# A change to a kernel

A Trainium2 kernel in raw Bass. Each change is traced through the code before it is run; then its result is given, and at the end why.

## The inputs

From the reference program:

~~~python
kernel_name = 'mk_xattn_ffn_d2_seqx_r4_4afe63'
~~~

The reference program's inputs, by name, type and shape:

~~~text
x: float32 [16, 128, 512]
ctx_1024: float32 [16, 128, 256]
fside_BxSx2_0: float32 [16, 128, 2]
L0_xattn_Wq: float32 [512, 2048]
L0_xattn_Wk: float32 [256, 2048]
L0_xattn_Wv: float32 [256, 2048]
L0_xattn_Wo: float32 [2048, 512]
L0_xattn_gq: float32 [128]
L0_xattn_gk: float32 [128]
L0_ffn_W1: float32 [1024, 512]
L0_ffn_b1: float32 [1024]
L0_ffn_W2: float32 [1024, 1024]
L0_ffn_b2: float32 [1024]
L0_ffn_W3: float32 [512, 1024]
L0_ffn_b3: float32 [512]
L1_xattn_Wq: float32 [512, 512]
L1_xattn_Wkv: float32 [256, 1024]
L1_xattn_Wout: float32 [512, 512]
L1_xattn_bout: float32 [512]
L1_ffn_W_q: float32 [512, 128]
L1_ffn_keys: float32 [2, 64, 64]
L1_ffn_down_embed: float32 [1024, 512]
L1_ffn_up_embed: float32 [1024, 512]
L1_ffn_gate_w: float32 [512, 2048]
L1_ffn_up_w: float32 [512, 2048]
L1_ffn_down_w: float32 [2048, 512]
~~~

## The kernel

This version passes the check below. Parts that the changes do not touch are left out, as marked.

~~~python
from contextlib import ExitStack
import concourse.bass as bass
from concourse import mybir
ALU = mybir.AluOpType
ACT = mybir.ActivationFunctionType
AX = mybir.AxisListType
F32 = mybir.dt.float32
F32R = mybir.dt.float32r
I32 = mybir.dt.int32
U32 = mybir.dt.uint32
P = 128
T = 2048
NB = 16
DM = 512
KD = DM // P
# ... lines 16 to 21 left out
def spots_of(start, text):
    words = text.split()
    out, at = {}, int(1024 * start)
    for name, kb in zip(words[::2], words[1::2]):
        out[name] = at
        at += int(1024 * float(kb))
    return out
# ... lines 29 to 41 left out
        last = dve.scalar_tensor_tensor(out, t_a, 1.5, out, ALU.add, ALU.mult)
# ... lines 43 to 55 left out
def l0_attention(place, sem, bank, ident, ident_in, x, ctxT, wq, wk, wv, wo, gq, gk, x1):
    H, D, HALF, G = 16, 128, 8, 4
# ... lines 58 to 60 left out
    spots = spots_of(0, """wq0_hi 8 wq0_lo 8 wq1_hi 8 wq1_lo 8 wk0_hi 4 wk0_lo 4 wk1_hi 4 wk1_lo 4 wv0_hi 4 wv0_lo 4
# ... lines 62 to 67 left out
    def sb(name, shape, dtype):
        return place(name, shape, dtype, spots[name])
# ... lines 70 to 110 left out
    S = {n: sem("a_" + n) for n in names}
    def at(n, s):
        return S[n], s + 1
    def there(s):
        return not isinstance(s, int) or 0 <= s < STEPS
# ... lines 116 to 123 left out
              "wo1": later_tiles(12)},
# ... lines 125 to 137 left out
    def split_hi(act, n, h):
# ... lines 139 to 141 left out
        act.activation(home(n, 0), staged(n, h), ACT.Copy).then_inc(S[f"{n}_hi"], 1)
# ... lines 143 to 160 left out
    def sync(sp, ahead):
# ... lines 162 to 170 left out
        def load_ctx(s):
# ... lines 172 to 174 left out
            sp.dma_start(ctx_in[:], ctxT[:, :, bass.ds(row, P)]).then_inc(S["ctx_loaded"], 16)
        def store(s):
            row, col = sp.snap((s - NB) * P), sp.snap((s - NB) * DM)
            sp.wait_ge(S["y_added"], s + 1)
            sp.dma_start(x1[bass.ds(row, P), :], xres[:].rearrange("p b d -> p (b d)")[:, bass.ds(col, DM)]).then_inc(S["stored"], 16)
        def step(s, second_half=True, storing=True):
            now = s if isinstance(s, int) else None
            if now == FIRST:
                load_res(0)
                load_ctx(0)
                sp.dma_start(ident[:], ident_in).then_inc(S["ident_loaded"], 16)
# ... lines 186 to 213 left out
    def gpsimd(pool, ahead):
        def fetch(n, h, after=()):
            q, k, v, o = (w[h].rearrange("(k p) w -> p k w", p=P) for w in (wq, wk, wv, wo))
            src = {"wq0": q[:, :, 0:G * D], "wq1": q[:, :, G * D:W], "wv": v, "wk": k, "wo0": o[:, 0:G], "wo1": o[:, G:2 * G]}[n]
# ... lines 218 to 235 left out
        def step(s, roots=False):
            now = s if isinstance(s, int) else None
            if now == FIRST:
                for n in ("wq0", "wk", "wq1", "wv", "wo0", "wo1"):
                    fetch(n, 0)
                for i, value in enumerate((D * EPS, -0.5, EPS)):
# ... lines 242 to 264 left out
            if now == NB - 1:
                fetch("wo0", 1, after=[("wk0", 2), ("wk1", 2)])
                fetch("wo1", 1, after=[("wq1", 2)])
        all_steps(pool, step, roots=True)
    def tensor(pe, ahead):
        def turn(out_bank, src, what):
            for j in range(4):
                t = pe.transpose(bank[out_bank][:, j * P:(j + 1) * P], src[:, j * P:(j + 1) * P], ident[:])
            t.then_inc(S[what], 1)
        def turn_x(s):
# ... lines 275 to 277 left out
            turn(2, xn, "xT_turned")
        def queries(s, g):
            if g == 0:
                pe.wait_ge(*at("xT_lo", s))
            new_weights(pe, s, f"wq{g}")
            pairs = [((xTp[0][:, k, :], xTp[1][:, k, :]), (wqp[g][0][:, k, :], wqp[g][1][:, k, :])) for k in range(KD)]
            product(pe, bank[(7, 3)[g]][:], pairs).then_inc(S[f"q_made{g}"], 1)
        def keys(s, g):
# ... lines 286 to 300 left out
        def turn_q(s, g):
            if g == 0:
                pe.wait_ge(*at("q_copied0", s))
            elif there(s - 1):
                pe.wait_ge(*at("y_added", s - 1))
            turn((1, 0)[g], q_sb[g], f"q_turned{g}")
        def turn_k(s, g):
            pe.wait_ge(*at(f"k_normed{g}", s))
            if g == 1:
                pe.wait_ge(*at("exped0", s))
            elif there(s - 1):
                pe.wait_ge(*at("oT_lo1", s - 1))
            turn((6, 1)[g], k_sb[g], f"k_turned{g}")
# ... lines 314 to 321 left out
        def turn_p(s, g):
# ... lines 323 to 325 left out
            turn((0, 3)[g], flat(prob[g]), f"p_turned{g}")
        def mix(s, g):
# ... lines 328 to 333 left out
            mm.then_inc(S[f"mixed{g}"], 1)
        def output(s, g):
            pe.wait_ge(*at(f"oT_lo{g}", s))
            new_weights(pe, s, f"wo{g}")
# ... lines 338 to 340 left out
        def step(s):
            now = s if isinstance(s, int) else None
            if there(s):
                keys(s, 0)
# ... lines 345 to 351 left out
            if there(s):
                keys(s, 1)
# ... lines 354 to 396 left out
    def scalar(act, ahead):
        def split_xT(s):
# ... lines 399 to 401 left out
            act.activation(flat(xTp[0]), bank[2][:], ACT.Copy).then_inc(S["xT_hi"], 1)
        def split_ctx(s):
            act.wait_ge(S["ctx_loaded"], 16 * (s + 1))
            if there(s - 1):
                act.wait_ge(*at("v_made1", s - 1))
            act.activation(ctxp[0][:], ctx_in[:], ACT.Copy).then_inc(S["ctx_hi"], 1)
        def square_q(s, g):
            act.wait_ge(*at(f"q_copied{g}", s))
            for j in range(G):
                a = act.activation(junk[g][:, j, :], q_sb[g][:, j * D:(j + 1) * D], ACT.Square, accum_out=ssq[g][:, 0, j:j + 1])
            a.then_inc(S[f"q_squared{g}"], 1)
        def square_k(s, g):
            act.wait_ge(*at(f"k_made{g}", s))
            for j in range(G):
                a = act.activation(junk[g][:, G + j, :], bank[(4, 5)[g]][:, j * D:(j + 1) * D], ACT.Square,
                                   accum_out=ssq[g][:, 1, j:j + 1])
            a.then_inc(S[f"k_squared{g}"], 1)
        def copy_v(s, g):
            act.wait_ge(*at(f"v_made{g}", s))
            act.activation(v_sb[g][:], bank[(6, 3)[g]][:], ACT.Copy).then_inc(S[f"v_copied{g}"], 1)
        def copy_qT(s, g):
            act.wait_ge(*at(f"q_turned{g}", s))
            act.activation(qT_sb[g][:], bank[(1, 0)[g]][:], ACT.Copy).then_inc(S[f"qT_copied{g}"], 1)
# ... lines 425 to 431 left out
        def split_o(s, g):
            act.wait_ge(*at(f"mixed{g}", s))
            act.activation(flat(oTp[g][0]), bank[(0, 6)[g]][:], ACT.Copy).then_inc(S[f"oT_hi{g}"], 1)
        def step(s):
# ... lines 436 to 493 left out
            if now in (0, NB):
                split_hi(act, "wo1", now // NB)
# ... lines 496 to 503 left out
    def vector(dve, ahead):
        chain = [0]
        def then(ins):
            chain[0] = chain[0] + 1
            ins.then_inc(S["s_turn"], 1)
            dve.wait_ge(S["s_turn"], chain[0])
# ... lines 510 to 537 left out
        def norm_k(s, g):
            dve.wait_ge(*at(f"rms_ready{g}", s))
            dve.tensor_tensor(k_sb[g][:].rearrange("p (h d) -> p h d", h=G),
                              bank[(4, 5)[g]][:].rearrange("p (h d) -> p h d", h=G),
                              rms[g][:, 0, G:2 * G].unsqueeze(2).to_broadcast([P, G, D]), ALU.mult
# ... lines 543 to 546 left out
        def maxima(s, g):
            dve.wait_ge(*at(f"scored{g}", s))
            then(dve.tensor_reduce(mx[g][:, 0, :], bank[(1, 3)[g]][:].rearrange("p (h k) -> p h k", h=G),
                                   AX.X, ALU.max))
# ... lines 551 to 560 left out
        def split_o(s, g):
            dve.wait_ge(*at(f"oT_hi{g}", s))
            dve.tensor_tensor(flat(oTp[g][1]), bank[(0, 6)[g]][:], flat(oTp[g][0]), ALU.subtract).then_inc(S[f"oT_lo{g}"], 1)
# ... lines 564 to 567 left out
        def step(s, first_half=False):
# ... lines 569 to 588 left out
            if now == NB + 1:
                split_lo(dve, "wo1", 1)
# ... lines 591 to 652 left out
            if now == FIRST:
                dve.wait_ge(S["g_loaded"], 32)
                then(dve.scalar_tensor_tensor(gqk[:, 2:3], gqk[:, 0:1], float(D) ** 0.5, gqk[:, 1:2], ALU.mult, ALU.mult))
# ... lines 656 to 658 left out
            if now == 0:
                split_lo(dve, "wo1", 0)
        all_steps(dve, step, first_half=True)
    return S, {"sync": sync, "gpsimd": gpsimd, "tensor": tensor, "scalar": scalar, "vector": vector}
def l0_ffn(place, sem, bank, ident, A, x1, w1, b1, w2, b2, w3, b3, x2):
# ... lines 664 to 670 left out
    spots = spots_of(0, "xT_hi 8 xT_lo 8 h1_hi 16 h1_lo 16 " + " ".join(f"w2{n}_hi 4 w2{n}_lo 4" for n in range(6))
                     + " w1_hi 16 w1_lo 16 stage0 4 stage1 4 x_in0 2 x_in1 2 res0 2 res1 2 b3 2 h20_hi 2 h20_lo 2 h21_hi 2")
    spots |= spots_of(152, "w26_hi 4 w26_lo 4 w27_hi 4 w27_lo 4 " + " ".join(f"w3{n}_hi 4 w3{n}_lo 4" for n in range(4))
                      + " relu0 2 relu1 2 h21_lo 2 b12 .0625 bn .03125 mv .03125 root .03125 constants .03125")
    def sb(name, shape, dtype):
        return place("f_" + name, shape, dtype, spots[name])
# ... lines 677 to 694 left out
    names = """x_loaded0 x_loaded1 res_loaded0 res_loaded1 b12_loaded b3_loaded w_first0 w_first1 w_staged0 w_staged1 w_hi w_cut set stats_ready
        eps_added ln_ready xn_ready xT_turned xT_hi xT_lo h_made h_hi relu_ready h_lo y_made bias_added y_added stored0 stored1
        s_turn""".split()
    S = {n: sem("f_" + n) for n in names}
# ... lines 699 to 721 left out
    def fetch(engine, i):
        if i >= 2:
            engine.wait_ge(S["w_cut"], i - 1)
        engine.dma_start(raw(i), source(i)).then_inc(S[f"w_first{i}" if i < 2 else f"w_staged{i % 2}"], 16)
    FREE = {("w2", 0): "v_made0", ("w2", 1): "v_made1", ("w3", 0): "y_added"}
    def split_hi(act, i):
        act.wait_ge(S[f"w_first{i}" if i < 2 else f"w_staged{i % 2}"], 16 * max(1, i // 2))
        if ORDER[i] in FREE:
            act.wait_ge(A[FREE[ORDER[i]]], 2 * NB)
        act.activation(home(i, 0), raw(i), ACT.Copy).then_inc(S["w_hi"], 1)
# ... lines 732 to 745 left out
    def loads_ahead(sp, s):
        if s == AHEAD_FROM:
            sp.wait_ge(A["stored"], 16 * 8)
            fetch(sp, 0)
            fetch(sp, 1)
        if s == AHEAD_FROM + 3:
            sp.wait_ge(A["stored"], 16 * 11)
# ... lines 753 to 761 left out
    def sync(sp, ahead):
        def load_res(c, j, first=False, last=False):
# ... lines 764 to 766 left out
            elif not (first and j < 2):
                sp.wait_ge(S[f"stored{j % 2}"], 16 * (2 * c + j // 2))
            there, _ = kept_there(c, j, last)
            sp.dma_start(kept_in(j, last)[:], x1[bass.ds(row, P), :]).then_inc(there, 16)
        def store(c, j, last=False):
            row = sp.snap((c * TPC + j) * P)
            sp.wait_ge(S["y_added"], tile_of(c, j))
            sp.dma_start(x2[bass.ds(row, P), :], kept_in(j, last)[:]).then_inc(S[f"stored{j % 2}"], 16)
# ... lines 775 to 783 left out
        sp.wait_ge(A["stored"], 16 * NB)
# ... lines 785 to 792 left out
        ahead["loads"](sp)
        for j in range(TPC):
            store(NC - 1, j, last=True)
        for i in range(2):
            sp.wait_ge(S[f"stored{i}"], 16 * 2 * NC)
# ... lines 798 to 820 left out
        def add_bias(c, j, last=False):
# ... lines 822 to 848 left out
    def turn_x(pe, c, j):
# ... lines 850 to 852 left out
        for k in range(KD):
            t = pe.transpose(tile_bank(c, j)[:, k * P:(k + 1) * P], x_in[j % 2][:, k * P:(k + 1) * P], ident[:])
# ... lines 855 to 866 left out
    def tensor(pe, ahead):
# ... lines 868 to 877 left out
        def output(c, m, first):
# ... lines 879 to 883 left out
            elif m == 0:
# ... lines 885 to 907 left out
    def split_x_hi(act, c, j):
        act.wait_ge(S["xT_turned"], tile_of(c, j))
        out = xTp[0][:, :, j * P:(j + 1) * P]
        act.activation(out, tile_bank(c, j).rearrange("p (k t) -> p k t", k=KD), ACT.Copy).then_inc(S["xT_hi"], 1)
    def hidden_hi(act, c, layer, m):
        if isinstance(c, int) and c == 0 and m == 0:
            if layer == 0:
                act.wait_ge(S["b12_loaded"], 32)
            else:
                act.wait_ge(A["stored"], 16 * NB)
# ... lines 918 to 974 left out
        def add_y(c, j, last=False):
# ... lines 976 to 1017 left out
    over = {"hidden_made": hidden_made, "relu_read": relu_read, "outputs_added": outputs_added, "attention_over": attention_over}
    ahead = {"loads": loads_ahead, "gpsimd": gpsimd_ahead, "root": root, "turn_x": turn_x, "hidden1": hidden1, "split_hi": split_hi,
# ... lines 1020 to 1026 stand in the diff
    TWO_PI = (6.28125, 0.0019350051879882812, 3.0199158198e-07)
    ROUND = 1.5 * 2.0 ** 23
    spots = spots_of(0, """xn 2 xT_hi 2 xT_lo 2 ctx_in 1 ctx_hi 1 ctx_lo 1 qk0 2 qk1 2 rotA0 2 sin2 1 qkT0 4 qkT1 4 v 4 wo_hi 8 wo_lo 8
        bo 2 yn0 2 rotA1 2 rotB0 2 rotB1 2 ang 2 roped0 4 roped1 4 x_all 32 wq_hi 8 wq_lo 8 wkv_hi 8 wkv_lo 8 stage 8""")
# ... lines 1031 to 1037 stand in the diff
    def parts(name, shape):
        return sb(name + "_hi", shape, F32R), sb(name + "_lo", shape, F32R)
    wqp, wkvp, wop = parts("wq", [P, KD, DM]), parts("wkv", [P, KC, 2 * DM]), parts("wo", [P, KD, DM])
    stage = sb("stage", [P, 2048], F32)
    xn, bor = (sb(n, [P, DM], F32) for n in ("xn", "bo"))
# ... lines 1043 to 1046 left out
    pos_sb = sb("pos", [P, NB, 2], F32)
    ang = sb("ang", [P, 4, NB * ROT], F32)
    cos2 = sb("cos2", [P, NB, D], F32)
    sin2 = sb("sin2", [P, NB, D], F32)
    cos_now = sb("cos_now", [P, D], F32)
    qk = [sb(f"qk{i}", [P, H, D], F32) for i in range(2)]
    rotA = [sb(f"rotA{i}", [P, H, D], F32) for i in range(2)]
# ... lines 1054 to 1059 stand in the diff
    rden = sb("rden", [P, DM], F32)
    o_sb = sb("o", [P, DM], F32)
    oTp = parts("oT", [P, KD, P])
# ... lines 1063 to 1069 left out
    yT = parts("yT", [P, KD, SHORT * P])
    yT3 = parts("yT3", [P, KD, (NB - SHORT) * P])
    wr_in, wrp = sb("wr_in", [P, KD, P], F32), parts("wr", [P, KD, P])
# ... lines 1073 to 1083 stand in the diff
    TILES = [slice(t, t + 1) for t in range(4)] + [slice(t, t + 4) for t in (4, 8, 12)]
    def free_to_use(engine):
        engine.wait_ge(S["cleared"], 1)
    def at(n, s):
        return S[n], s + 1
    def there(s):
        return not isinstance(s, int) or 0 <= s < NB
# ... lines 1091 to 1100 left out
    def load_x(sp, i):
        tiles = TILES[i]
        sp.dma_start(x_all[:, tiles, :], x2.rearrange("(b p) d -> p b d", p=P)[:, tiles, :]).then_inc(S[f"x_loaded{i}"], 16)
    def load_ctx(sp, s):
# ... lines 1105 to 1107 left out
        sp.dma_start(ctx_in[:], ctxT[:, :, bass.ds(row, P)]).then_inc(S["ctx_loaded"], 16)
    def load_weights(sp, n):
        if n > 0:
            sp.wait_ge(S["w_cut"], n)
        sp.dma_start(stage[:], (wq, wkv, wo)[n].rearrange("(k p) w -> p k w", p=P)).then_inc(S["w_staged"], 16)
    def first_load(sp):
        load_weights(sp, 0)
    def loads_ahead(sp):
        sp.dma_start(pos_sb[:], pos.rearrange("(b p) c -> p b c", p=P)).then_inc(S["pos_loaded"], 16)
        free_to_use(sp)
        over["hidden_made"](sp, 0, 7)
        load_ctx(sp, 0)
        load_weights(sp, 1)
        over["hidden_made"](sp, 1, 2)
# ... lines 1122 to 1124 left out
        over["hidden_made"](sp, 1, 3)
        load_x(sp, 4)
        over["hidden_made"](sp, 1, 4)
        load_x(sp, 5)
        over["hidden_made"](sp, 1, 7)
        sp.dma_start(bor[:], bo).then_inc(S["bo_loaded"], 16)
        load_ctx(sp, 1)
    def sync(sp, ahead):
        def store(s):
# ... lines 1134 to 1139 stand in the diff
            if there(s - 1):
                store(s - 1)
# ... lines 1142 to 1150 stand in the diff
        pool.wait_ge(*at("stats_ready", s))
        pool.tensor_tensor(ln_t[:], mv[:, 1:2], constants[:, 0:1], ALU.add).then_inc(S["ln_eps"], 1)
        pool.wait_ge(*at("ln_eps", s))
# ... lines 1154 to 1157 left out
    def by_cosine(pool, s, i):
        pool.wait_ge(*at(("q_copied", "k_copied")[i], s))
        if there(s - 1):
            pool.wait_ge(*at(f"roped{i}", s - 1))
        pool.wait_ge(*at("cos_here", s))
        pool.tensor_tensor(rotA[i][:], qk[i][:], cos_now[:].unsqueeze(1).to_broadcast([P, H, D]), ALU.mult).then_inc(S[f"rotA{i}"], 1)
    def split_o(pool, s):
        pool.wait_ge(*at("oT_hi", s))
        pool.tensor_tensor(oTp[1][:].rearrange("p k t -> p (k t)"), o_sb[:], oTp[0][:].rearrange("p k t -> p (k t)"),
                           ALU.subtract).then_inc(S["oT_lo"], 1)
# ... lines 1168 to 1174 left out
    def clear_ahead(pool):
        over["attention_over"](pool)
        for numbers in over["semaphores"]:
# ... lines 1178 to 1181 left out
        for i, value in enumerate((0.0, 1.0, 0.0)):
            pool.memset(ones[:, i * D:(i + 1) * D], value).then_inc(S["pads_set"], 1)
    def gpsimd_ahead(pool):
        split_ctx(pool, 0)
        over["hidden_made"](pool, 1, 1)
        pool.memset(roped[0][:], 0.0).then_inc(S["pads_set"], 1)
        pool.memset(roped[1][:], -1.0).then_inc(S["pads_set"], 1)
# ... lines 1189 to 1195 left out
        over["hidden_made"](pool, 1, 7)
        pool.memset(v_sb[:], 0.0).then_inc(S["pads_set"], 1)
    def gpsimd(pool, ahead):
# ... lines 1199 to 1202 left out
        def cut_wr():
            pool.wait_ge(S["w_hi"], 4)
            pool.tensor_tensor(wrp[1][:], wr_in[:], wrp[0][:], ALU.subtract).then_inc(S["w_cut"], 1)
# ... lines 1206 to 1225 left out
        pool.wait_ge(S["bo_loaded"], 16)
# ... lines 1227 to 1229 left out
        pool.wait_ge(*at("shifted1", NB - 1))
# ... lines 1231 to 1234 left out
    def turn(pe, b, src, what):
        for k in range(4):
            t = pe.transpose(bank[b][:, k * P:(k + 1) * P], src[:, k * P:(k + 1) * P], ident[:])
        t.then_inc(S[what], 1)
    def four_tiles(i, f):
        return roped[i][:].rearrange("p h w -> p (h w)")[:, 4 * P * f:4 * P * (f + 1)]
    def project(pe, b, act, kt, wp, cols, what):
        pairs = [((act[0][:, k, :], act[1][:, k, :]), (wp[0][:, k, cols], wp[1][:, k, cols])) for k in range(kt)]
        product(pe, bank[b][:], pairs).then_inc(S[what], 1)
    def x_bank(s):
# ... lines 1245 to 1253 stand in the diff
        pe.wait_ge(*at("xT_lo", s))
        if isinstance(s, int) and s == 0:
            pe.wait_ge(S["w_cut"], 1)
        elif there(s - 3):
            pe.wait_ge(*at("o_ready", s - 3))
        elif s == 2:
            pe.wait_ge(*at("q1_in", 0))
        project(pe, 7, xTp, KD, wqp, slice(0, DM), "q_made")
    def keys(pe, s):
# ... lines 1263 to 1265 left out
        elif there(s - 2):
# ... lines 1267 to 1273 left out
    def turn_q(pe, s, f):
# ... lines 1275 to 1278 left out
        elif there(s + 1):
            pe.wait_ge(*at("q_copied", s + 1))
        turn(pe, (4, 7)[f], four_tiles(0, f), f"q{f}_turned")
    def turn_k(pe, s, f):
# ... lines 1283 to 1285 left out
        elif turned_here(s - 3):
            pe.wait_ge(*at("yT_lo", s - 3))
        turn(pe, (4, 5)[f], four_tiles(1, f), f"k{f}_turned")
    def score(pe, s, f):
        pe.wait_ge(*at(f"q{f}_in", s))
        pe.wait_ge(*at(f"k{f}_in", s))
        if f == 0 and there(s - 1):
            pe.wait_ge(*at("exped1", s - 1))
        for t in range(4):
            for j in range(4):
                rows = slice(PAD * j, PAD * j + D)
# ... lines 1297 to 1309 stand in the diff
            for j in range(4):
                rows = slice(PAD * j, PAD * j + D + 1)
                mm = pe.matmul(bank[j][:, t * P:(t + 1) * P], qkT[1][rows, 4 * f + t, :],
                               qkT[0][rows, 4 * f + t, :], start=True, stop=True)
        mm.then_inc(S[f"shifted{f}"], 1)
    def mix(pe, s):
        pe.wait_ge(*at("v_copied", s))
        for t in range(4):
            for f in range(2):
                for j in range(4):
                    mm = pe.matmul(bank[7][PAD * j:PAD * (j + 1), t * P:(t + 1) * P], v_sb[:, 8 * t + 2 * j + f, :],
                                   probT[f][:, j, t, :], start=f == 0, stop=f == 1)
        mm.then_inc(S["mixed"], 1)
    def sum_up(pe, s):
        pe.wait_ge(*at("exped1", s))
# ... lines 1325 to 1328 left out
        for f in range(2):
            for j in range(4):
                mm = pe.matmul(bank[6][PAD * j:PAD * (j + 1), :], ones[:, D * (1 - f):D * (3 - f)],
                               probT[f][:, j, :, :].rearrange("p t q -> p (t q)"), start=f == 0, stop=f == 1)
        mm.then_inc(S["summed"], 1)
    def output(pe, s):
        pe.wait_ge(*at("oT_lo", s))
# ... lines 1336 to 1342 left out
    def y_bank(t):
        return {13: 4, 14: 7, 15: 7}.get(t, 5) if isinstance(t, int) else 5
# ... lines 1345 to 1353 stand in the diff
            pe.wait_ge(*at("yT_lo", t - 1))
        turn(pe, y_bank(t), yn_of(t), "yT_turned")
    def yT_of(c, part, k):
        return yT[part][:, k, c * TOKENS:(c + 1) * TOKENS] if c < 3 else yT3[part][:, k, :]
    def route_queries(pe, c):
        if c == 0:
            pe.wait_ge(S["w_cut"], 4)
            pe.wait_ge(*at("yT_lo", SHORT))
        if c == 1:
            pe.wait_ge(*at("yT_lo", SHORT + 1))
        if c == 2:
            pe.wait_ge(S["z_ready"], 2)
        if c == 3:
            pe.wait_ge(*at("yT_lo", NB - 1))
        pairs = [((wrp[0][:, k, :], wrp[1][:, k, :]), (yT_of(c, 0, k), yT_of(c, 1, k))) for k in range(KD)]
        product(pe, bank[(5, 4, 5, 1)[c]][:], pairs).then_inc(S["rq_made"], 1)
    def route(pe, g):
        if g == 0:
            pe.wait_ge(S["keys_loaded"], 32)
# ... lines 1373 to 1379 left out
    def tensor_ahead(pe, m):
# ... lines 1381 to 1383 left out
        if m == 4:
            queries(pe, 0)
            keys(pe, 0)
# ... lines 1387 to 1390 left out
        if m == 7:
            over["relu_read"](pe, 6)
            turn_q(pe, 0, 0)
    def tensor(pe, ahead):
        def step(s):
# ... lines 1396 to 1402 stand in the diff
            if there(s + 1):
                turn_q(pe, s + 1, 0)
# ... lines 1405 to 1426 left out
                sum_up(pe, s)
            if there(s + 1):
# ... lines 1429 to 1435 stand in the diff
            if there(s + 3):
                turn_x(pe, s + 3)
        turn_k(pe, 0, 0)
        turn_q(pe, 0, 1)
        over["relu_read"](pe, 7)
        turn_k(pe, 0, 1)
        values(pe, 0)
# ... lines 1443 to 1449 stand in the diff
        ahead["tensor"](pe, 0)
        route_queries(pe, 1)
# ... lines 1452 to 1460 left out
    def ctx_hi(act, s):
        act.wait_ge(S["ctx_loaded"], 16 * (s + 1))
        if there(s - 1):
            act.wait_ge(*at("v_made", s - 1))
        act.activation(ctxp[0][:], ctx_in[:], ACT.Copy).then_inc(S["ctx_hi"], 1)
    def x_hi(act, s):
        act.wait_ge(*at("xT_turned", s))
        act.activation(xTp[0][:].rearrange("p k t -> p (k t)"), bank[x_bank(s)][:], ACT.Copy).then_inc(S["xT_hi"], 1)
    def copy_qk(act, s, i):
        act.wait_ge(*at(("q_made", "k_made")[i], s))
        if there(s - 1):
            act.wait_ge(*at(f"roped{i}", s - 1))
        act.activation(qk[i][:].rearrange("p h d -> p (h d)"), bank[(7, 6)[i]][:], ACT.Copy
                       ).then_inc(S[("q_copied", "k_copied")[i]], 1)
    def copy_v(act, s):
        act.wait_ge(*at("v_made", s))
        if there(s - 1):
            act.wait_ge(*at("mixed", s - 1))
        else:
            act.wait_ge(S["pads_set"], 6)
        own = v_sb[:].rearrange("p h w -> p (h w)").rearrange("p (g u d) -> p g u d", u=4, d=D)[:, :, 0:4:3, :]
        act.activation(own, bank[5][:].rearrange("p (g f d) -> p g f d", f=2, d=D), ACT.Copy
                       ).then_inc(S["v_copied"], 1)
    def turned_in(act, s, i, f):
        what = "qk"[i]
# ... lines 1486 to 1495 stand in the diff
                       ).then_inc(S[f"exped{f}"], 1)
    def o_hi(act, s):
        act.wait_ge(*at("o_ready", s))
        if there(s - 1):
            act.wait_ge(*at("y_made", s - 1))
        act.activation(oTp[0][:].rearrange("p k t -> p (k t)"), o_sb[:], ACT.Copy).then_inc(S["oT_hi"], 1)
    def cut_hi(act, n):
        hi = (wqp, wkvp, wop)[n][0]
        act.wait_ge(S["w_staged"], 16 * (n + 1))
        act.activation(hi[:].rearrange("p k w -> p (k w)"), stage[:], ACT.Copy).then_inc(S["w_hi"], 1)
# ... lines 1506 to 1525 left out
    def y_hi(act, t):
# ... lines 1527 to 1529 left out
        act.activation(yT_tile(t, 0), bank[y_bank(t)].rearrange("p (k t) -> p k t", k=KD), ACT.Copy).then_inc(S["yT_hi"], 1)
    def keep_routes(act, g):
        act.wait_ge(S["routed"], g + 1)
        act.activation(r[g // 2][:, 4 * (g % 2):4 * (g % 2) + 4].rearrange("p t i k -> p (t i k)"), bank[ROUTE_BANK[g]][:], ACT.Copy
                       ).then_inc(S["r_kept"], 1)
    def scalar(act, ahead):
        def cut_wr():
            act.wait_ge(S["w_staged"], 16 * 4)
            act.activation(wrp[0][:], wr_in[:], ACT.Copy).then_inc(S["w_hi"], 1)
        def step(s):
# ... lines 1540 to 1542 left out
                act.wait_ge(*at("v_made", NB - 1))
                ahead["scalar"](act, 0)
            if there(s + 1) and not (isinstance(s, int) and s == 0):
# ... lines 1546 to 1552 stand in the diff
                y_hi(act, s - 2)
            if isinstance(s, int) and s == NB - 1:
                y_hi(act, SHORT)
# ... lines 1556 to 1560 left out
                turned_in(act, s + 1, 1, 0)
                turned_in(act, s + 1, 1, 1)
            if there(s + 2):
# ... lines 1564 to 1570 stand in the diff
                copy_v(act, s + 1)
            if there(s + 3):
                x_hi(act, s + 3)
# ... lines 1574 to 1577 left out
        turned_in(act, 0, 0, 1)
        turned_in(act, 0, 1, 1)
        cut_hi(act, 2)
# ... lines 1581 to 1587 stand in the diff
        o_hi(act, NB - 1)
        ahead["scalar"](act, 2)
# ... lines 1590 to 1595 left out
    def then(dve, ins):
        chain[0] = chain[0] + 1
        ins.then_inc(S["s_turn"], 1)
        dve.wait_ge(S["s_turn"], chain[0])
    def angles(dve):
        a = ang[:, 0, :].rearrange("p (b c j) -> p b c j", b=NB, c=2)
        dve.wait_ge(S["pos_loaded"], 16)
# ... lines 1603 to 1636 left out
    def copy_cosines(dve, s):
        if there(s - 1):
            dve.wait_ge(*at("rotA1", s - 1))
        dve.tensor_copy(cos_now[:], cos2[:].rearrange("p b d -> p (b d)")[:, bass.ds(s * D, D)]
# ... lines 1641 to 1645 left out
    def by_sine(dve, s, i):
        dve.wait_ge(*at(("q_copied", "k_copied")[i], s))
        t = sin2[:].rearrange("p b d -> p (b d)")[:, bass.ds(s * D, D)].rearrange("p (r k) -> p r k", k=2)
        for k in range(2):
            out = rotB[i][:].rearrange("p h (r k) -> p h r k", k=2)[:, :, :, k]
            src = qk[i][:].rearrange("p h (r k) -> p h r k", k=2)[:, :, :, 1 - k]
            dve.tensor_tensor(out, src, t[:, :, k].unsqueeze(1).to_broadcast([P, H, ROT]), ALU.mult
# ... lines 1653 to 1667 stand in the diff
    def normalise(dve, s):
        dve.wait_ge(*at("rden_ready", s))
        dve.wait_ge(*at("mixed", s))
        if there(s - 1):
            dve.wait_ge(*at("oT_lo", s - 1))
        dve.tensor_tensor(o_sb[:], bank[7][:], rden[:], ALU.mult).then_inc(S["o_ready"], 1)
# ... lines 1674 to 1687 left out
        before = t - 2 if isinstance(t, int) and t > SHORT else t - 1
# ... lines 1689 to 1693 left out
    def y_lo(dve, t):
        dve.wait_ge(*at("yT_hi", t))
        dve.tensor_tensor(yT_tile(t, 1), bank[y_bank(t)].rearrange("p (k t) -> p k t", k=KD), yT_tile(t, 0), ALU.subtract
                          ).then_inc(S["yT_lo"], 1)
# ... lines 1698 to 1738 left out
    def vector(dve, ahead):
        def step(s):
# ... lines 1741 to 1777 left out
                maxima(dve, s + 1, 1)
            if there(s):
# ... lines 1780 to 1785 stand in the diff
        all_steps(dve, step)
        dve.sem_clear(S["s_turn"])
# ... lines 1788 to 1800 left out
    ahead = {"first_load": first_load, "clear": clear_ahead, "loads": loads_ahead, "gpsimd": gpsimd_ahead, "tensor": tensor_ahead, "scalar": scalar_ahead, "vector": vector_ahead}
    known = {"stored": S["stored"], "s_turn": S["s_turn"], "keys_loaded": S["keys_loaded"], "r_kept": S["r_kept"], "z_ready": S["z_ready"],
             "yT_lo": S["yT_lo"], "y": x_all, "ln": ln_y, "yT_of": yT_of, "r": r}
# ... lines 1804 to 1808 left out
def l1_mlp_experts(place, sem, bank, before, x3, table, gate, up, down, iota, out):
    TOP, NE, SLOTS, PER = 8, 1024, 6, 2
# ... lines 1811 to 1814 left out
    spots = spots_of(96, "stage 12 up0 4 hi0 12 gate0 4") | spots_of(28, "down0 4 down1 4 prod1_hi 2 prod1_lo 2 x_in0 2 x_in1 2")
    spots |= spots_of(152, "hi1 12 prod0_hi 2 prod0_lo 2 gate1 4 up1 4") | spots_of(50, "gated0 2 gated1 2 sums 1 top .25 place .25")
    spots |= spots_of(48, "placef .25 best .125 which .125 half .25 halff .25 total .03125 ex .125 key_of .25")
    spots |= spots_of(200, "junk 2 hot 1 row .5 share .5 dot .5 act_of .5 coef .5") | spots_of(206.96875, "iota .03125")
    spots |= spots_of(16, "ring0 4 ring1 4 ring4 4") | spots_of(56, "ring2 4 ring3 4") | spots_of(44, "ring5 4")
    def sb(name, shape, dtype):
        return place("m_" + name, shape, dtype, spots[name])
# ... lines 1822 to 1830 left out
    top = sb("top", [P, 4, 2, TOP], F32)
    where = sb("place", [P, 4, 2, TOP], U32)
# ... lines 1833 to 1848 left out
    names = """w_hi w_cut gate_made up_made silu_ready prod_ready prod_hi prod_lo y_made y_added
        below exp_ready chosen dotted silued spent""".split()
    names = ["w_staged", "x_loaded0", "x_loaded1"] + [f"got{i}" for i in range(SLOTS)] + names
    S = {n: sem("m_" + n) for n in names}
    S |= {n: before[n] for n in ("stored", "s_turn")}
# ... lines 1854 to 1874 left out
    def load_weights(sp, pair):
        if pair:
            sp.wait_ge(S["w_cut"], CUTS * pair)
        for dst, src in pieces(pair):
            sp.dma_start(dst, src).then_inc(S["w_staged"], 16)
    def first_load(sp):
        load_weights(sp, 0)
        sp.dma_start(iota_sb[:], iota[:, 0:TOP]).then_inc(before["keys_loaded"], 16)
    def sync(sp):
        def load_x(t):
            if t >= 2:
                sp.wait_ge(S["dotted"], (t - 1) * TOP // PER)
            sp.dma_start(x_in[t % 2][:], x3[t * P:(t + 1) * P, :]).then_inc(S[f"x_loaded{t % 2}"], 16)
        load_weights(sp, 1)
        sp.wait_ge(S["stored"], 16 * NB)
# ... lines 1890 to 1899 left out
        for t in range(NB):
            sp.wait_ge(S["y_added"], TPC * (PAIRS - 1) * NC + t + 1)
            sp.wait_ge(S["spent"], (t + 1) * TOP // PER)
            sp.dma_start(out[t * P:(t + 1) * P, :], y[:, t, :]).then_inc(S["stored"], 16)
        sp.wait_ge(S["stored"], 2 * 16 * NB)
# ... lines 1905 to 1920 left out
    def tensor(pe):
# ... lines 1922 to 1937 left out
        def two_pairs(o):
            for slot in range(2):
                for c in range(NC):
# ... lines 1941 to 1943 left out
                    if isinstance(n, int) and n == 0:
                        pe.wait_ge(S["w_cut"], CUTS)
                        pe.wait_ge(before["yT_lo"], NB)
# ... lines 1947 to 1954 left out
    def cut_first(act, part):
        cols = slice(2 * NG * part, 2 * NG + ND * part)
        act.wait_ge(S["w_staged"], 48)
        act.activation(hi[0][:, cols], stage[:, cols], ACT.Copy).then_inc(S["w_hi"], 1)
    def gates(act, n, j):
# ... lines 1960 to 1964 left out
        act.activation(prodp[j][0][:], gated[j][:], ACT.Copy).then_inc(S["prod_hi"], 1)
# ... lines 1966 to 1970 left out
    def scalar(act):
        def cut(pair):
            act.wait_ge(S["w_staged"], 48 * (pair + 1))
            if pair >= 2:
                act.wait_ge(S["y_added"], TPC * (pair - 1) * NC)
            act.activation(hi[pair % 2][:], stage[:], ACT.Copy).then_inc(S["w_hi"], 1)
# ... lines 1977 to 2033 left out
    def vector(dve):
        chain = [0]
        def then(ins):
            chain[0] = chain[0] + 1
            ins.then_inc(S["s_turn"], 1)
            dve.wait_ge(S["s_turn"], chain[0])
# ... lines 2040 to 2044 left out
        def choose(g):
            mine = [r[g // 2][:, 4 * (g % 2) + t] for t in range(4)]
            dve.wait_ge(before["r_kept"], g + 1)
            for t in range(4):
                for i in range(2):
                    last = dve.max(top[:, t, i, :], mine[t][:, i, :])
            then(last)
            for t in range(4):
                for i in range(2):
                    last = dve.max_index(where[:, t, i, :], top[:, t, i, :], mine[t][:, i, :])
            then(dve.tensor_tensor(sums[:], top[:, :, 0, :].unsqueeze(3).to_broadcast([P, 4, TOP, TOP]),
                                   top[:, :, 1, :].unsqueeze(2).to_broadcast([P, 4, TOP, TOP]), ALU.add))
# ... lines 2057 to 2069 left out
        def find_rows(g):
            tiles = slice(4 * g, 4 * g + 4)
            for i in range(2):
# ... lines 2073 to 2075 left out
                then(dve.tensor_reduce(key_of[:, i], hot[:], AX.X, ALU.add))
# ... lines 2077 to 2079 left out
            then(dve.tensor_reduce(total[:, 0, :], ex[:], AX.X, ALU.add))
# ... lines 2081 to 2106 left out
        dve.wait_ge(before["keys_loaded"], 32)
        CUT_AT = ((1, 1), (2, 0), (2, 1))
        pending = []
        for n in range(STEPS):
            dve.sem_clear(S["s_turn"])
            chain[0] = 0
            for j in range(J):
                if n:
                    multiply(dve, n, j)
                if j == 0 and n:
                    if n == 1:
                        dve.wait_ge(S["stored"], 16 * NB)
# ... lines 2119 to 2142 left out
            out.append(range(n, n + 1))
    return out
def build(nc, a, out):
# ... lines 2146 to 2151 stand in the diff
            stage_sems.append(nc.alloc_semaphore(name=name))
            return stage_sems[-1]
        def stage_ends():
# ... lines 2155 to 2157 left out
        four_banks = top.enter_context(nc.psum_tensor("four_banks", [P, 2048], F32))
        bank = [four_banks[:, 512 * i:512 * (i + 1)] for i in range(4)]
        bank += [top.enter_context(nc.psum_tensor(f"bank{i}", [P, 512], F32))[:] for i in range(4, 8)]
        ident = top.enter_context(nc.sbuf_tensor("ident", [P, P], F32))
        base = nc.sbuf_base
        def place(name, shape, dtype, spot):
            return nc.alloc_sbuf_tensor_at(name, shape, dtype, offset=base + spot)
        done, programs0 = l0_attention(place, sem, bank, ident, a["ident"], a["x"], a["ctxT"], a["wq0"], a["wk0"], a["wv0"], a["wo0"],
                                       a["gq"], a["gk"], x1)
        over, ahead1, programs1 = l0_ffn(place, sem, bank, ident, done, x1, a["w1"], a["b1"], a["w2"], a["b2"], a["w3"], a["b3"], x2)
        free = [s for n, s in done.items() if not n.rstrip("012345").endswith(("loaded", "staged", "stored"))]
        over["semaphores"] = ranges_of([s.num for s in free])
        for s in free:
# ... lines 2171 to 2177 stand in the diff
            def _(sp):
                programs0["sync"](sp, ahead1)
                programs1["sync"](sp, ahead2)
# ... lines 2181 to 2207 left out
def kernel(x, ctx_1024, fside_BxSx2_0, L0_xattn_Wq, L0_xattn_Wk, L0_xattn_Wv, L0_xattn_Wo, L0_xattn_gq, L0_xattn_gk,
# ... lines 2209 to 2224 left out
    laid_out = {
        "ident": np.eye(P, dtype=np.float32),
        "x": np.asarray(x).reshape(T, DM),
        "ctxT": np.asarray(ctx_1024).reshape(T, KC, P).transpose(2, 1, 0),
# ... lines 2229 to 2234 left out
        "pos": np.asarray(fside_BxSx2_0).reshape(T, 2),
        "wq1": by_heads(L1_xattn_Wq), "wkv": np.concatenate([by_heads(wkv1[:, :DM]), wkv1[:, DM:]], 1),
        "wo1": np.asarray(L1_xattn_Wout),
        "bo": on_rows(np.asarray(L1_xattn_bout)),
        "wr": np.asarray(L1_ffn_W_q),
        "keys": np.concatenate([np.asarray(L1_ffn_keys)] * 2, 1).transpose(1, 0, 2),
# ... lines 2241 to 2245 left out
    given = {name[3:]: nc.dram_tensor(name, v.shape, mybir.dt.from_np(v.dtype), kind="ExternalInput").ap()
             for name, v in arrays.items()}
    build(nc, given, nc.dram_tensor("out_0", (T, DM), F32, kind="ExternalOutput").ap())
    return _run(nc, [arrays], core_ids=[0]).results[0]["out_0"].reshape(16, 128, 512)
~~~

## The check

Each version is built for the chip and then run in the instruction-level simulator with its race detector on. The run must end, and the outputs must be finite and agree with the reference within bounds. A version can fail by a data race, a semaphore race, a deadlock, NaN or inf, wrong values, a read of memory that it has not written, or a refusal by the build. The simulator fills memory that was never written with NaN and refuses most reads of bytes that still belong to an earlier tile.

## Change 1, to the kernel above

~~~diff
--- before.py
+++ after.py
@@ -1020,7 +1020,7 @@
              "split_x_hi": split_x_hi, "hidden_hi": hidden_hi, "statistics": statistics, "layer_norm": layer_norm,
              "split_x_lo": split_x_lo, "hidden_lo": hidden_lo}
     return over, ahead, {"sync": sync, "gpsimd": gpsimd, "tensor": tensor, "scalar": scalar, "vector": vector}
-def l1_attention(place, sem, bank, score_banks, ident, over, x2, ctxT, pos, wq, wkv, wo, bo, wr, keys_in, x3):
+def l1_attention(place, sem, bank, score_banks, ident, over, x2, ctxT, pos, wq, wkv, wo, bo, wr, keys_in, peaks, x3):
     H, D, PAD = 32, 16, 32
     ROT = D // 2
     BASE = 10000.0
@@ -1031,7 +1031,7 @@
     spots |= spots_of(54, "cos2 1") | spots_of(152, "probT0 8 probT1 8 rden 2 o 2 oT_hi 2 oT_lo 2")
     spots |= spots_of(206.25, "pos .125 cos_now .0625 ones .1875 bn .03125 mv .03125 ln_t .03125 constants .03125 ln_y .125 "
                       "bn_y .03125 mv_y .03125 ln_yt .03125")
-    spots |= spots_of(128, "yT_hi 24") | spots_of(176, "yT_lo 24 wr_in 2 wr_hi 2 wr_lo 2") | spots_of(55.5, "keys .5")
+    spots |= spots_of(128, "yT_hi 24") | spots_of(176, "yT_lo 24 wr_in 2 wr_hi 2 wr_lo 2") | spots_of(55, "top0 .125 top1 .125 topT0 .125 topT1 .125 keys .5")
     spots |= spots_of(0, "yT3_hi 8 yT3_lo 8 z0 4 z1 4 r0 4") | spots_of(44, "r1 4 yn1 2") | spots_of(56, "z2 4 z3 4")
     def sb(name, shape, dtype):
         return place("l_" + name, shape, dtype, spots[name])
@@ -1054,6 +1054,8 @@
     rotB = [sb(f"rotB{i}", [P, H, D], F32) for i in range(2)]
     roped = [sb(f"roped{i}", [P, H, PAD], F32) for i in range(2)]
     qkT = [sb(f"qkT{i}", [P, 8, P], F32) for i in range(2)]
+    top = [sb(f"top{f}", [P, 32], F32) for f in range(2)]
+    topT = [sb(f"topT{f}", [P, 32], F32) for f in range(2)]
     v_sb = sb("v", [P, H, PAD], F32)
     ones = sb("ones", [P, 3 * D], F32)
     probT = [sb(f"probT{f}", [P, 4, 4, P], F32) for f in range(2)]
@@ -1073,11 +1075,11 @@
     key_sb = sb("keys", [P, 2, K], F32)
     z = [sb(f"z{c}", [P, 8, K, 2], F32) for c in range(4)]
     r = [sb(f"r{i}", [P, 8, 2, K], F32) for i in range(2)]
-    loads = """x_loaded0 x_loaded1 x_loaded2 x_loaded3 x_loaded4 x_loaded5 x_loaded6 ctx_loaded pos_loaded bo_loaded w_staged keys_loaded stored""".split()
+    loads = """x_loaded0 x_loaded1 x_loaded2 x_loaded3 x_loaded4 x_loaded5 x_loaded6 ctx_loaded pos_loaded bo_loaded w_staged keys_loaded stored m0_stored m1_stored m0_loaded m1_loaded""".split()
     names = """w_hi w_cut set pads_set stats_ready ln_eps ln_ready
         xn_ready xT_turned xT_hi xT_lo ctx_hi ctx_lo q_made k_made v_made q_copied k_copied v_copied rotA0 rotA1 rotB0
         rotB1 roped0 roped1 q0_turned q1_turned k0_turned k1_turned q0_in k0_in q1_in k1_in scored0 scored1 maxed0
-        maxed1 m0_turned m1_turned m0_in m1_in shifted0 shifted1 exped0 exped1 mixed summed o_ready oT_hi oT_lo
+        maxed1 m0_blocks m1_blocks shifted0 shifted1 exped0 exped1 mixed summed o_ready oT_hi oT_lo
         y_made y_added bo_added s_turn a_turn cos_here rden_ready
         stats_y ln_y_eps ln_y_ready yn_ready yT_turned yT_hi yT_lo rq_made z_ready routed r_kept""".split()
     S = {n: sem("l_" + n) for n in loads + ["cleared"] + names}
@@ -1134,6 +1136,13 @@
             row = sp.snap(s * P)
             sp.wait_ge(*at("y_added", s))
             sp.dma_start(x3[bass.ds(row, P), :], x_of(s)).then_inc(S["stored"], 16)
+        def move_maxima(s, f):
+            sp.wait_ge(*at(f"m{f}_blocks", s))
+            sp.dma_start(peaks[f].rearrange("p j t i -> (p j t) i"), topT[f][:]).then_inc(S[f"m{f}_stored"], 16)
+            sp.wait_ge(S[f"m{f}_stored"], 16 * (s + 1))
+            for j in range(4):
+                sp.dma_start(qkT[0][PAD * j + D:PAD * j + D + 1, 4 * f:4 * f + 4, :].rearrange("r t (p i) -> r t p i", p=4),
+                             peaks[f][:, j:j + 1].rearrange("p j t i -> j t p i")).then_inc(S[f"m{f}_loaded"], 16)
         def step(s):
             if there(s + 2):
                 load_ctx(sp, s + 2)
@@ -1142,9 +1151,14 @@
             if isinstance(s, int) and s == NB - 3:
                 sp.wait_ge(*at("q_made", NB - 1))
                 ahead["first_load"](sp)
+            if there(s + 1):
+                move_maxima(s + 1, 0)
+                move_maxima(s + 1, 1)
         load_x(sp, 6)
         sp.dma_start(wr_in[:], wr.rearrange("(k p) w -> p k w", p=P)).then_inc(S["w_staged"], 16)
         sp.dma_start(key_sb[:], keys_in).then_inc(S["keys_loaded"], 16)
+        move_maxima(0, 0)
+        move_maxima(0, 1)
         all_steps(sp, step)
         store(NB - 1)
     def root(pool, s):
@@ -1245,9 +1259,7 @@
         return {0: 6, 1: 7}.get(s, 4) if isinstance(s, int) else 4
     def turn_x(pe, s):
         pe.wait_ge(*at("xn_ready", s))
-        if there(s - 2):
-            pe.wait_ge(*at("m0_in", s - 2))
-        elif s == 1:
+        if isinstance(s, int) and s == 1:
             pe.wait_ge(*at("q_copied", 0))
         turn(pe, x_bank(s), xn[:], "xT_turned")
     def queries(pe, s):
@@ -1297,13 +1309,8 @@
                 mm = pe.matmul(bank[j][:, t * P:(t + 1) * P], qkT[0][rows, 4 * f + t, :],
                                qkT[1][rows, 4 * f + t, :], start=True, stop=True)
         mm.then_inc(S[f"scored{f}"], 1)
-    def turn_m(pe, s, f):
-        pe.wait_ge(*at(f"maxed{f}", s))
-        if f:
-            pe.wait_ge(*at("v_copied", s))
-        turn(pe, (4, 5)[f], four_tiles(0, f), f"m{f}_turned")
     def score_shifted(pe, s, f):
-        pe.wait_ge(*at(f"m{f}_in", s))
+        pe.wait_ge(S[f"m{f}_loaded"], 64 * (s + 1))
         if f:
             pe.wait_ge(*at("exped0", s))
         for t in range(4):
@@ -1345,9 +1352,9 @@
     def turn_y(pe, t):
         pe.wait_ge(*at("yn_ready", t))
         if turned_here(t):
-            pe.wait_ge(*at("m1_in", t + 2))
+            pe.wait_ge(*at("v_copied", t + 2))
         elif t == SHORT:
-            pe.wait_ge(*at("m1_in", NB - 1))
+            pe.wait_ge(*at("v_copied", NB - 1))
         elif t == SHORT + 2:
             pe.wait_ge(*at("o_ready", NB - 1))
         elif t == SHORT + 3:
@@ -1396,7 +1403,6 @@
             if there(s + 1) and not (isinstance(s, int) and s == 0):
                 keys(pe, s + 1)
             if there(s):
-                turn_m(pe, s, 1)
                 score_shifted(pe, s, 0)
             if there(s - 1):
                 output(pe, s - 1)
@@ -1429,7 +1435,6 @@
                 if not no_queries:
                     turn_q(pe, s + 1, 1)
                 values(pe, s + 1)
-                turn_m(pe, s + 1, 0)
                 score(pe, s + 1, 1)
             if there(s):
                 mix(pe, s)
@@ -1443,7 +1448,6 @@
         over["outputs_added"](pe)
         score(pe, 0, 0)
         keys(pe, 1)
-        turn_m(pe, 0, 0)
         score(pe, 0, 1)
         turn_x(pe, 2)
         all_steps(pe, step)
@@ -1486,10 +1490,6 @@
         act.wait_ge(*at(f"{what}{f}_turned", s))
         act.activation(qkT[i][:, 4 * f:4 * f + 4, :].rearrange("p k t -> p (k t)"), bank[((4, 7), (4, 5))[i][f]][:],
                        ACT.Copy).then_inc(S[f"{what}{f}_in"], 1)
-    def maxima_in(act, s, f):
-        act.wait_ge(*at(f"m{f}_turned", s))
-        act.activation(qkT[0][:, 4 * f:4 * f + 4, :].rearrange("p k t -> p (k t)"), bank[(4, 5)[f]][:],
-                       ACT.Copy).then_inc(S[f"m{f}_in"], 1)
     def exps(act, s, f):
         act.wait_ge(*at(f"shifted{f}", s))
         act.activation(probT[f][:].rearrange("p j t q -> p (j t q)"), score_banks, ACT.Exp, scale=D ** -0.5
@@ -1546,7 +1546,6 @@
                 copy_qk(act, s + 1, 1)
             if there(s):
                 exps(act, s, 0)
-                maxima_in(act, s, 1)
             if there(s + 1):
                 turned_in(act, s + 1, 0, 0)
             if turned_here(s - 2):
@@ -1564,7 +1563,6 @@
                 copy_qk(act, s + 2, 0)
             if there(s + 1):
                 turned_in(act, s + 1, 0, 1)
-                maxima_in(act, s + 1, 0)
             if there(s + 2):
                 ctx_hi(act, s + 2)
             if there(s + 1):
@@ -1581,7 +1579,6 @@
         ctx_hi(act, 1)
         copy_v(act, 0)
         copy_qk(act, 1, 1)
-        maxima_in(act, 0, 0)
         x_hi(act, 2)
         all_steps(act, step)
         ahead["scalar"](act, 1)
@@ -1653,15 +1650,16 @@
                               ).then_inc(S[f"rotB{i}"], 1)
     def rope(dve, s, i):
         if there(s - 1):
-            dve.wait_ge(*at(("m1_turned", "k1_turned")[i], s - 1))
+            dve.wait_ge(*at(("q1_turned", "k1_turned")[i], s - 1))
         dve.wait_ge(S[f"rotB{i}"], 2 * (s + 1))
         dve.wait_ge(*at(f"rotA{i}", s))
         dve.tensor_tensor(roped[i][:, :, 0:D], rotA[i][:], rotB[i][:], ALU.add).then_inc(S[f"roped{i}"], 1)
     def maxima(dve, s, f):
         dve.wait_ge(*at(f"scored{f}", s))
-        m = roped[0][:].rearrange("p (t j) w -> p j t w", j=4)[:, :, 4 * f:4 * f + 4, D]
-        dve.tensor_reduce(m, score_banks.rearrange("p (j t k) -> p j t k", j=4, t=4), AX.X, ALU.max
-                          ).then_inc(S[f"maxed{f}"], 1)
+        dve.tensor_reduce(top[f][:, 0:4 * 4].rearrange("p (j t) -> p j t", j=4),
+                          score_banks.rearrange("p (j t k) -> p j t k", j=4, t=4), AX.X, ALU.max).then_inc(S[f"maxed{f}"], 1)
+        dve.wait_ge(*at(f"maxed{f}", s))
+        dve.transpose(topT[f][:], top[f][:]).then_inc(S[f"m{f}_blocks"], 1)
     def invert(dve, s):
         dve.wait_ge(*at("summed", s))
         dve.reciprocal(rden[:], bank[6][:]).then_inc(S["rden_ready"], 1)
@@ -1780,6 +1778,9 @@
                 normalise(dve, s)
             if there(s + 2):
                 by_sine(dve, s + 2, 0)
+        for f in range(2):
+            last = dve.memset(top[f][:, 4 * 4:], 0.0)
+        then(dve, last)
         maxima(dve, 0, 0)
         by_sine(dve, 1, 1)
         maxima(dve, 0, 1)
@@ -2146,6 +2147,7 @@
     x1 = nc.dram_tensor("x1", (T, DM), F32).ap()
     x2 = nc.dram_tensor("x2", (T, DM), F32).ap()
     x3 = nc.dram_tensor("x3", (T, DM), F32).ap()
+    peaks = nc.dram_tensor("peaks", (2, 4, 8, 4, 32), F32).ap()
     with ExitStack() as top:
         stage_sems = []
         def sem(name):
@@ -2171,7 +2173,7 @@
             nc.release_semaphore(s)
             stage_sems.remove(s)
         known, ahead2, programs2 = l1_attention(place, sem, bank, four_banks[:], ident, over, x2, a["ctxT"], a["pos"], a["wq1"], a["wkv"],
-                                         a["wo1"], a["bo"], a["wr"], a["keys"], x3)
+                                         a["wo1"], a["bo"], a["wr"], a["keys"], peaks, x3)
         ahead3, programs3 = l1_mlp_experts(place, sem, bank, known, x3, a["table"], a["gate"], a["up"], a["down"], a["iota"], out)
         with nc.Block() as block:
             @block.sync
~~~

### Trace

1. The hunks, in order.
- `l1_attention` gains the argument `peaks`.
- Spots: `top0 top1 topT0 topT1`, 128 B each, from 55 KiB; `keys` follows.
- `top[f]`, `topT[f]`: `[P, 32]` fp32 in SBUF.
- Semaphores: `m0_stored m1_stored m0_loaded m1_loaded m0_blocks m1_blocks` are added; `m*_turned`, `m*_in` go.
- `move_maxima`: one store `topT[f]` to `peaks[f]`, four loads into row `PAD*j + D` of `qkT[0]`.
- It is called for tile 0 before the loop and for `s + 1` at the end of the sync `step`.
- `turn_x` loses its wait on `m0_in(s-2)` (bank 4).
- `turn_m` goes (banks 4, 5); `score_shifted` waits on `m{f}_loaded >= 64*(s+1)`.
- `turn_y` waits on `v_copied` in place of `m1_in` (bank 5).
- Calls to `turn_m` and `maxima_in` are removed.
- `rope(s, 0)` waits on `q1_turned(s-1)`.
- `maxima` reduces into `top[f][:, 0:16]`, then `dve.transpose` into `topT[f]`.
- A memset of `top[f][:, 16:]` at the start of `vector`.
- `peaks` is a DRAM tensor of shape (2, 4, 8, 4, 32).

2. Space. 55 KiB is byte 56320; four tiles of 128 B end at 56832, which is 55.5 KiB, so `keys` keeps its place. `cos2` holds 16 × 16 × 4 = 1024 B from 54 KiB and ends at 56320. In the first list `roped1` runs from 52 to 56 KiB only if the sum says so: xn to ctx_lo 9, qk0 to sin2 16, qkT 24, v 28, wo 44, bo to ang 56. So `ang` has 54 to 56 KiB by its spot, but its shape `[P, 4, NB * ROT]` is 512 × 4 = 2048 B, bytes 55296 to 57344. The new tiles overlap `ang`, as do `cos2` and `keys`. `angles` runs on VectorE; its call site is left out. The memset stands in `vector`, after `rope` of tile 0 has consumed the sines through `then` chains and `rotB` waits on the same engine, so `ang` is dead by then on the printed evidence.

3. The earlier owner of those bytes. In the `l0_ffn` list: xT 0 to 16, h1 16 to 48, `w20_hi` 48 to 52, `w20_lo` 52 to 56. The memset and `key_sb` load both land in `w20_lo`. `vector` of layer 1 follows the whole VectorE program of the ffn, whose `add_y` waits on results of matmuls that come after the hidden layers; matmuls complete in program order, as the Trainium skill states under "PSUM — Partial Sum Buffer". `ang` already wrote these bytes earlier still. No conflict shows.

4. Layout. `top[f][p, 4j + t]` is the maximum for query p. The Trainium skill, "VectorE: DVE Perf Modes", says the VectorE transpose works on 32×32 blocks: `topT[32b + c, i] = top[32b + i, c]`. The store maps partition `32p + 4j + t` to `peaks[f][p, j, t, :]`, with j up to 7; j of 4 to 7 carries the memset zeros, so all 128 × 32 elements are written and none is NaN. The load for j takes `peaks[f][:, j]` as (1, t, p, i) into partition `32j + 16`, column `32p + i` of tile `4f + t`. That is the maximum of query `32p + i` for bank j, tile t, matching `rows = slice(PAD * j, PAD * j + D + 1)`. The DMA has SBUF and DRAM operands, a contiguous last dim of 32, and the partition in dim 0.

5. Counts. Store: 16 per tile, wait `16*(s+1)`: 16, 128 for s = 7, 256 for s = 15. Loads: 64 per tile, wait 64, 512, 1024. Can loads of tile s+1 fill the count for s? They follow `m{f}_blocks(s+1)`, after `scored{f}(s+1)`, which TensorE issues after its wait in `score_shifted(s, f)`. The wait is met by its own four DMAs only.

6. Reuse of `peaks`, `topT`, `top`. The store for s+1 waits `m_blocks(s+1)`, after `scored(s+1)`, after TensorE waited `m_loaded(s)`: the loads of s are complete, and they were issued after the wait on `m_stored(s)`. So the store, the transpose into `topT` and the next reduce into `top` are each ordered. The memset for f = 0 carries no semaphore, but `then(dve, last)` covers the later memset before `maxima(dve, 0, 0)`.

7. `qkT[0]` row 16. `turned_in(s, 0, f)` writes all partitions of tiles `4f..4f+3`; `score` waits `q{f}_in(s)`, so the DMA comes after. The DMA of s precedes `shifted{f}(s)`; `turn_q(s+1, 0)` follows `score_shifted(s, 0)` in the step. For f = 1, where `no_queries` does not hold, `turn_q(s+1, 1)` stands after `sum_up(s)`, which waits `exped1(s)`. Closed on the printed lines.

8. `score_banks`. `score(s, 1)` and `score_shifted(s, 0)` overwrite banks 0 to 3. Formerly `turn_m(pe, s + 1, 0)` stood just before `score(pe, s + 1, 1)` and held `pe.wait_ge(*at(f"maxed{f}", s))`. That wait made the f = 1 scores wait until `maxima(s+1, 0)` had finished reading the banks. It is gone. `score` now waits only `q1_in`, `k1_in`, and `exped1(s-1)` for f = 0 alone.

9. Tile 0 by hand. TensorE: `score(pe, 0, 0)`, `keys(pe, 1)`, `score(pe, 0, 1)`. VectorE: memsets, `maxima(dve, 0, 0)`, which waits `scored0 >= 1` and reads all four banks. `score(0, 1)` waits `q1_in >= 1` and `k1_in >= 1`, raised by `turned_in(act, 0, 0, 1)` and `turned_in(act, 0, 1, 1)`, which depend on turns issued before `score(0, 0)`. The waits of `keys` are mostly left out; the printed branch concerns `s - 2`, absent for s = 1. No printed line links `maxed0` to the matmuls of `score(0, 1)`. TensorE writes banks 0 to 3 while VectorE reduces them; the PSUM page cited above calls two engines on one bank and quadrant a collision with wrong reads.

10. The second lost wait. `turn_m(pe, s, 1)` stood before `score_shifted(pe, s, 0)` and waited `maxed1(s)`. Now `score_shifted(0, 0)` waits only `m0_loaded >= 64`, which descends from `maxima(0, 0)`, not from `maxima(0, 1)`. It overwrites banks 0 to 3 while `maxima(0, 1)` may read them. This repeats for every s up to 15.

11. Remaining places. `turn_x(2)` writes bank 4; its last printed readers for tile 0 are `q0_in` and `k0_in`, both waited by `score(0, 0)`; later users of bank 4 are left out. `turn_y` waits `v_copied`, the last read of bank 5 before it. `rope(s, 0)` waits `q1_turned(s-1)`, the last read of `roped[0]`. Deadlock: sync blocks in `move_maxima(0, 1)` before `step(0)` loads context 2, and `maxima(0, 1)` needs only contexts 0 and 1, loaded in `loads_ahead`; no cycle shows.

12. Weighing. Shapes, counts and first writes hold, and the build has no visible ground to refuse. The unordered write of `score(0, 1)` against the read of `maxima(0, 0)` comes first, at tile 0, and step 10 gives a second pair that no wait orders. The race detector should report a data race on banks 0 to 3 before wrong values reach the output.

Verdict before the run: it fails with a data race (chance of passing: 5 in 100).

### Result

The version failed with a data race.

~~~text
PsumBankConflict: PSUM bank conflict (core 0): PE WRITE(four_banks) and the earlier DVE READ(four_banks) both use PSUM bank 0, partitions 0-31, and nothing orders them: the earlier instruction is DVE instruction #1003 and engine PE is only synchronized with DVE instructions through #1000.
Prior Instruction I-12043 : DVE TensorReduce wait:S[l_scored0]>=1 out=[dt.float32@l_top0_189_set:[[32, 128], [1, 16]]] in=[dt.float32@four_banks_set:[[2048, 128], [128, 16], [1, 128]]] op=AluOpType.max axis=AxisListType.X  update:S[l_maxed0]++1
Current Instruction I-5927 :  PE Matmult wait:S[l_k1_in]>=1 out=[dt.float32@four_banks_set:[[2048, 128], [1, 128]]] in=[dt.float32@l_qkT1_188_set+512:[[1024, 16], [1, 128]], dt.float32@l_qkT0_187_set+512:[[1024, 16], [1, 128]]] start_tensor_calc=True stop_tensor_calc=True tile_size=(32, 128) tile_position=(0, 0) 
~~~

## Trying a fix

Steps 8 and 9 found this: PE Matmult I-5927, in score(0, 1), waits l_k1_in>=1 and overwrites bank 0 while DVE #1003, the l_maxed0 reduction, reads it; PE is ordered only through #1000. Step 10's maxed1 gap is the same slip, so both lost waits must return.

~~~diff
--- before.py
+++ after.py
@@ -1302,4 +1302,6 @@
         pe.wait_ge(*at(f"q{f}_in", s))
         pe.wait_ge(*at(f"k{f}_in", s))
+        if f:
+            pe.wait_ge(*at("maxed0", s))
         if f == 0 and there(s - 1):
             pe.wait_ge(*at("exped1", s - 1))
@@ -1312,4 +1314,6 @@
     def score_shifted(pe, s, f):
         pe.wait_ge(S[f"m{f}_loaded"], 64 * (s + 1))
+        if f == 0:
+            pe.wait_ge(*at("maxed1", s))
         if f:
             pe.wait_ge(*at("exped0", s))
~~~

The two waits stand where turn_m formerly supplied them, so each reduction finishes before TensorE overwrites banks 0 to 3. Their increments depend only on scores already issued, so they add no cycle. The maxima still travel through peaks, and counts 16 and 64 per tile are unchanged. The remaining risk is a fault hidden behind the first one: a left-out bank 4 or 5 wait that leaned on turn_m, or the DMA layout. Passing is likely. Chance of passing: 85 in 100.

The patched version passed the check.

The run confirms that the two waits cure the fault in the simulator (not run on a chip): each reduction now ends before TensorE overwrites banks 0 to 3. They restore order that `turn_m` held and undo no part of the change; TensorE gives up only running ahead of the maxima. The wait on `maxed1` was not tested alone. The forecast said that the increments depend only on scores already issued. VectorE runs in order, so `maxed1` of tile 0 also follows `by_sine(dve, 1, 1)`, which waits on `k_copied` of tile 1; `keys(pe, 1)` is issued before both new waits, so this closes no cycle. The forecast's worry about left-out waits on banks 4 and 5 did not show as a fault.

## Why change 1 failed

The rule comes from the Trainium skill, "PSUM — Partial Sum Buffer": two engines may not use one bank and quadrant at once, so a semaphore must order them. Before the change, `pe.wait_ge(*at(f"maxed{f}", s))` in `turn_m` protected these banks, once ahead of `score(s, 1)` and once ahead of `score_shifted(s, 0)`. The other two passes, `score(s, 0)` from the second tile on and `score_shifted(s, 1)`, have their own waits on `exped1` and `exped0`.

A chip would be harmed wherever the two overlap: that page reports `PSUM_COLLISION`, status 1004 and wrong reads (not run on a chip).

The trace in hindsight. Steps 8 and 9 decided it, naming the pair in the message.

The message settles the doubt of step 9: the left-out waits of `keys(pe, 1)` did not order TensorE after the reduce. The second pair, step 10, was not reported. For tile 0, `turn_x(pe, 2)` stands before `score_shifted(pe, 0, 0)` and waits on `xn_ready`, and the place where that is raised is left out; for later tiles the pair rests partly on left-out waits such as those of `keys`. So the printed lines do not prove step 10; the patched version orders it by waiting on `maxed1`.

Several steps rested on left-out lines: step 2 (the call site of `angles`), steps 5 and 6 (where `score(s+1, 0)` and `score_shifted(s, 1)` are issued), and step 11 (the later users of banks 4 and 5). The patched version keeps those lines and the four loads that step 5 counts, and the simulator found no fault there; that settles nothing about the chip.

To carry over. When a change deletes a step of an engine, list the waits it held and check whether the instructions that the engine issues later relied on them, here before TensorE overwrites PSUM banks that another engine uses.
